# A change to a kernel

A Trainium2 kernel in raw Bass. Each change is traced through the code before it is run; then its result is given, and at the end why.

## The inputs

From the reference program:

~~~python
kernel_name = 'mk_seq_preln_d2_jaxref_r8_1abd85'
~~~

The reference program's inputs, by name, type and shape:

~~~text
L0_attn_z: float32 [2, 1024, 128]
L0_attn_wq: float32 [128, 64]
L0_attn_wk: float32 [128, 64]
L0_attn_wv: float32 [128, 64]
L0_attn_fcq_w: float32 [64, 1024]
L0_attn_fcq_b: float32 [1024]
L0_attn_fck_w: float32 [64, 1024]
L0_attn_fck_b: float32 [1024]
L0_attn_fcv_w: float32 [64, 1024]
L0_attn_fcv_b: float32 [1024]
L0_attn_fco_w: float32 [1024, 128]
L0_attn_fco_b: float32 [128]
L0_ffn_router_w: float32 [8, 128]
L0_ffn_up_proj: float32 [8, 128, 256]
L0_ffn_down_proj: float32 [8, 128, 128]
L1_attn_W_kv_down: float32 [128, 128]
L1_attn_W_k_up: float32 [128, 128]
L1_attn_W_v_up: float32 [128, 128]
L1_attn_W_q: float32 [128, 128]
L1_attn_W_q_rope: float32 [128, 32]
L1_attn_W_k_rope: float32 [128, 32]
L1_attn_W_o: float32 [128, 128]
L1_ffn_Wr1: float32 [128, 32]
L1_ffn_br1: float32 [32]
L1_ffn_Wr2: float32 [32, 8]
L1_ffn_br2: float32 [8]
L1_ffn_Ws1: float32 [128, 512]
L1_ffn_bs1: float32 [512]
L1_ffn_Ws2: float32 [512, 128]
L1_ffn_bs2: float32 [128]
L1_ffn_We1: float32 [8, 128, 512]
L1_ffn_be1: float32 [8, 512]
L1_ffn_We2: float32 [8, 512, 128]
L1_ffn_be2: float32 [8, 128]
~~~

## The kernel

This version passes the check below. Parts that the changes do not touch are left out, as marked.

~~~python
import numpy as np
from contextlib import ExitStack
import concourse.bass as bass
from concourse import mybir
F32 = mybir.dt.float32
F32R = mybir.dt.float32r
U32 = mybir.dt.uint32
ACT = mybir.ActivationFunctionType
ALU = mybir.AluOpType
AX = mybir.AxisListType
ds, ts = bass.ds, bass.ts
P = 128
E = 128
B, T = 2, 1024
N = B * T
NT = N // P
TT = T // P
BLK = 512
NBLK = N // BLK
TPB = BLK // P
# ... lines 21 to 25 left out
H1, D1, DR = 16, 8, 32
QUADS = H1 // 4
STEPS1 = B * QUADS
SCALE1 = float(D1 + DR) ** -0.5
# ... lines 30 to 36 left out
        ins = nc.vector.bn_stats(m.stats[:, t, :], m.x[:, t, :])
# ... lines 38 to 40 left out
        ins = nc.vector.bn_aggr(m.mv[:, t, :], m.stats[:, t, :])
# ... lines 42 to 52 left out
        at = TPB * j + t
        ins = nc.vector.tensor_scalar(m.xn[:, j % 2, t, :], m.x[:, at, :], m.mv[:, at, 0:1], m.rstd[:, at:at + 1],
                                      ALU.subtract, ALU.mult)
# ... lines 56 to 61 left out
        ins = nc.tensor.transpose(tr[j % 2][:, ts(t, P)], m.xn[:, j % 2, t, :], m.ident[:, :])
# ... lines 63 to 71 left out
        def sb(name, shape, dt=F32):
            return ctx.enter_context(nc.sbuf_tensor(name, shape, dt))
# ... lines 74 to 82 left out
        one = sb("one", [D0, 1])
# ... lines 84 to 96 left out
        def sem(name):
            return m.ctx.enter_context(nc.semaphore(name))
# ... lines 99 to 110 left out
        def product(a):
            return wc[:, a, 0:len(groups[a]) * (D0 + 1)].rearrange("p (h c) -> p h c", c=D0 + 1)
# ... lines 113 to 265 left out
    for kt in range(TT):
# ... lines 267 to 283 left out
RING = 3
def ring_of_pairs():
    tiles = [("UNIT", u) for u in range(len(in_psum(FIRST_UNITS)))]
# ... lines 287 to 289 left out
                tiles.append(("ST", 2 * TT * n + 2 * rest[0] + rest[1]))
            elif what == "UNIT" and rest[0] not in "rn":
                tiles.append(("UNIT", place(n, tuple(rest))))
    last = first_of(STEPS0)
    return tiles + [("UNIT", last), ("UNIT", last + 1)]
LAST_UNITS = [("l", 0), ("r", 0), ("n", 0), ("g", 0)]
def l0_attention(nc, m, d):
    with ExitStack() as ctx:
        def sb(name, shape, dt=F32):
            return ctx.enter_context(nc.sbuf_tensor(name, shape, dt))
        def sem(name):
            return m.ctx.enter_context(nc.semaphore(name))
        R2 = range(2)
        qq = [[sb(f"qq{a}{h}", [P, T], F32R) for h in R2] for a in R2]
        q2 = [[sb(f"q2_{a}{h}", [P, T], F32R) for h in R2] for a in R2]
        prob = [sb(f"prob{s}", [P, 2, T]) for s in range(4)]
        psum_k = [sb(f"psum_k{a}", [P, 2, T]) for a in R2]
        ut = sb("ut", [P, T])
# ... lines 308 to 313 left out
        mx = sb("mx", [P, 2, 2, TT])
        mmax = sb("mmax", [P, 2, TT])
        tcol = sb("tcol", [2 * TT, P])
        mrow = sb("mrow", [2 * TT, P], F32R)
        pv = ctx.enter_context(nc.psum_tensor("pv", [P, T], F32))
        pair = [ctx.enter_context(nc.psum_tensor(f"pair{i}", [P, 2, BLK], F32)) for i in range(RING)]
        tiles = ring_of_pairs()
        turn = {tile: i for i, tile in enumerate(tiles)}
        def buffer(kind, at):
            return pair[turn[(kind, at)] % RING]
        def await_buffer(pe, kind, at):
            i = turn[(kind, at)]
            if i >= RING:
                before, count = tiles[i - RING]
                pe.wait_ge(exp_done if before == "ST" else read, count + 1)
        cleared = sem("cleared")
        row_loaded, sums_moved, inv_ready = sem("row_loaded"), sem("sums_moved"), sem("inv_ready")
        filled, read = sem("work_filled"), sem("work_read")
        hi_done, mmax_ready = sem("hi_done"), sem("mmax_ready")
        st_filled, exp_done, pv_done, ut_ready = sem("st_filled"), sem("exp_done"), sem("pv_done"), sem("ut_ready")
        summed, norm_done = sem("summed"), sem("norm_done")
        block = ctx.enter_context(nc.Block())
        def batch(k):
            return T * (k // PAIRS)
# ... lines 338 to 405 left out
            def project(k, j, u):
                act.wait_ge(filled, u + 1)
                for h in R2:
                    head = 2 * (k % PAIRS) + h
                    nc.scalar.activation(qq[k % 2][h][:, ts(j, BLK)], buffer("UNIT", u)[:, h, :], ACT.Identity,
                                         bias=m.q_bias[:, head:head + 1]).then_inc(hi_done, 1)
            def keep_product(s, j):
                act.wait_ge(pv_done, 2 * TT * s + 2 * (TT - 1) + j + 1)
                if s:
                    act.wait_ge(norm_done, s)
                nc.scalar.copy(ut[:, ts(j, BLK)], pv[:, ts(j, BLK)]).then_inc(ut_ready, 1)
# ... lines 417 to 482 left out
            def run(units, base, done, ahead):
                seen = 0
                for kind, x in units:
                    unit(kind, x, base + seen, done if kind in "lrng" else ahead)
                    seen += kind not in "rn"
# ... lines 488 to 493 left out
        def _(pe):
# ... lines 495 to 529 left out
            def product(s, kt, j):
                pe.wait_ge(exp_done, 2 * TT * s + 2 * kt + j + 1)
                if kt == 0 and s:
                    pe.wait_ge(ut_ready, 2 * (s - 1) + j + 1)
                for h in R2:
                    ins = nc.tensor.matmul(pv[D0 * h:D0 * (h + 1), ts(j, BLK)], m.c_all[:, TT * (s // PAIRS) + kt, :],
                                           prob[kt % 4][:, h, ts(j, BLK)],
                                           start=(kt == 0), stop=(kt == TT - 1))
                ins.then_inc(pv_done, 1)
# ... lines 539 to 541 left out
            for n in range(STEPS0):
                for what, *rest in step_script(n):
# ... lines 544 to 550 left out
                    else:
# ... lines 552 to 557 left out
                        for h in R2:
                            buf = buffer("ST", at)[:, h, :]
# ... lines 560 to 572 left out
        def sem(name):
            return m.ctx.enter_context(nc.semaphore(name))
# ... lines 575 to 606 left out
def split_chunks(m):
    width = 9 * P
# ... lines 609 to 612 left out
        for at in range(0, size, width):
# ... lines 614 to 619 left out
def router(nc, m, d, layer, w_dram, w1_dram, b1_dram, b2_dram):
    L = str(layer)
    with ExitStack() as ctx:
        def sb(name, shape, dt=F32):
            return ctx.enter_context(nc.sbuf_tensor(name + "_r" + L, shape, dt))
        def sem(name):
            return m.ctx.enter_context(nc.semaphore(name + "_r" + L))
# ... lines 627 to 643 left out
        loaded, m.ln_step, m.std_ready = sem("loaded"), sem("ln_step"), sem("std_ready")
        xn_ready, transposed, xt_ready = sem("xn_ready"), sem("transposed"), sem("xt_ready")
        hid_filled, hid_ready, logits_done = sem("hid_filled"), sem("hid_ready"), sem("logits_done")
        step, shifted, exp_done, gate_ready = sem("step"), sem("shifted"), sem("exp_done"), sem("gate_ready")
# ... lines 648 to 682 left out
        def _(v):
            count = [0]
# ... lines 685 to 766 left out
        def _(pe):
            pe.wait_ge(loaded, 16 * n_loads)
            transpose_block(nc, pe, m, 0, tr, xn_ready, xt_ready, transposed)
            for j in range(NBLK):
# ... lines 771 to 779 left out
                src = m.xt_all if layer == 0 else hr
# ... lines 781 to 788 left out
def experts0(nc, m, d):
    with ExitStack() as ctx:
        def sb(name, shape, dt=F32):
            return ctx.enter_context(nc.sbuf_tensor(name, shape, dt))
        def pb(name, shape):
            return ctx.enter_context(nc.psum_tensor(name, shape, F32))
        def sem(name):
            return m.ctx.enter_context(nc.semaphore(name))
# ... lines 797 to 800 left out
        rest = [sb(f"hid0_rest{i}", [P, BLK], F32R) for i in range(R)]
# ... lines 802 to 814 left out
        def _(pe):
            with pe.Fori(0, NBLK) as j:
# ... lines 817 to 822 left out
                for e in range(NEXP):
                    if e >= 2:
                        pe.wait_ge(hid_done, NEXP * j + e - 1)
                    for half, h in ((0, h1), (1, h2)):
                        part = ts(half, P)
# ... lines 828 to 865 left out
        def _(v):
            with v.Fori(0, NBLK) as j:
                v.wait_ge(m.spread, 16 * (j + 1))
                for e in range(NEXP):
                    at = NEXP * j + e
# ... lines 871 to 882 left out
def l1_prologue(nc, m, d):
    with ExitStack() as ctx:
        def sb(name, shape, dt=F32):
            return ctx.enter_context(nc.sbuf_tensor(name, shape, dt))
        def pb(name, shape):
            return ctx.enter_context(nc.psum_tensor(name, shape, F32))
        def sem(name):
            return m.ctx.enter_context(nc.semaphore(name))
# ... lines 891 to 896 left out
        ca, cb, rot, low = ([sb(f"{n}{i}", [P, BLK]) for i in range(2)] for n in ("ca", "cb", "rot", "low"))
        hi = [sb(f"hi1_{i}", [P, BLK], F32R) for i in range(2)]
# ... lines 899 to 903 left out
        loaded, m.ln_step, m.std_ready = sem("loaded1"), sem("ln_step1"), sem("std_ready1")
# ... lines 905 to 908 left out
        cleared, m_ready = sem("v_cleared"), sem("m_ready")
# ... lines 910 to 919 left out
        def _(pool):
            nc.gpsimd.memset(v_rows, 0.0).then_inc(cleared, 1)
            pool.wait_ge(cleared, 1)
            nc.gpsimd.memset(v_rows[:, :, D1:D1 + 1], 1.0).then_inc(cleared, 1)
        @block.vector
        def _(v):
            layernorm_statistics(nc, v, m)
            def rotate(u):
# ... lines 928 to 932 left out
                nc.vector.tensor_tensor(cb[u % 2][:, :], rp[u % 2][1][:, :], cs[:, 1, pos], ALU.mult).then_inc(r_read, 1)
# ... lines 934 to 936 left out
            def pack(u):
                v.wait_ge(hi_ready, u + 1)
                _, dst, n = rotary[u % 2]
# ... lines 940 to 944 left out
            v.wait_ge(loaded, 16 * 8)
            v.wait_ge(cleared, 2)
            nc.vector.tensor_copy(m.identr[:, :], m.ident[:, :])
            nc.vector.tensor_copy(m.maskr[:, :, :], masks[:, :, :]).then_inc(m_ready, 1)
            for j in range(NBLK):
# ... lines 950 to 955 left out
                for t in range(TPB):
                    ins = nc.vector.tensor_copy(m.v_all[:, j // 2, :, TPB * (j % 2) + t, :, 0:D1],
                                                vp[:, t, :].rearrange("p (q g d) -> p q g d", q=QUADS, d=D1))
# ... lines 959 to 963 left out
        def _(act):
            deviation(nc, act, m)
            def copy_xt(j):
                act.wait_ge(transposed, j + 1)
                nc.scalar.copy(m.xt_all[:, ts(j, BLK)], tr[j % 2][:, :]).then_inc(xt_ready, 1)
            copy_xt(0)
            act.wait_ge(loaded, 16 * 8)
            for j in range(NBLK):
# ... lines 972 to 974 left out
                nc.scalar.copy(m.ck_all[:, ts(j, BLK)], ckp[:, :]).then_inc(ck_ready, 1)
                for u in (2 * j, 2 * j + 1):
# ... lines 977 to 980 left out
                    nc.scalar.activation(low[u % 2][:, :], rot[u % 2][:, :], ACT.Copy, scale=m.coef[:, c:c + 1])
                    nc.scalar.copy(hi[u % 2][:, :], rot[u % 2][:, :]).then_inc(hi_ready, 1)
        @block.tensor
        def _(pe):
            transpose_block(nc, pe, m, 0, tr, xn_ready, xt_ready, transposed)
            pe.wait_ge(loaded, 16 * 8)
            for j in range(NBLK):
# ... lines 988 to 992 left out
                nc.tensor.matmul(ckp[:, :], wkv[:, :], m.xt_all[:, ts(j, BLK)], start=True, stop=True
                                 ).then_inc(ck_filled, 1)
                for u in (2 * j, 2 * j + 1):
                    if u % 2:
                        pe.wait_ge(ck_ready, j + 1)
                        if j:
                            pe.wait_ge(v_read, j)
                        for t in range(TPB):
                            ins = nc.tensor.matmul(vp[:, t, :], m.ck_all[:, ts(TPB * j + t, P)], wv[:, :],
                                                   start=True, stop=True)
                        ins.then_inc(v_filled, 1)
                    if u >= 2:
                        pe.wait_ge(r_read, u - 1)
                    src, _, n = rotary[u % 2]
                    for s in range(2):
# ... lines 1008 to 1064 stand in the diff
            return ctx.enter_context(nc.sbuf_tensor(name, shape, dt))
        def sem(name):
            return m.ctx.enter_context(nc.semaphore(name))
        R2, R4 = range(2), range(4)
        HEAD = 3 * DR
# ... lines 1070 to 1367 stand in the diff
        at = [ctx.enter_context(nc.sbuf_tensor(f"at{i}", [P, BLK], F32)) for i in range(2)]
        tr = [ctx.enter_context(nc.psum_tensor(f"tr_o{i}", [P, BLK], F32)) for i in range(2)]
        out = [ctx.enter_context(nc.psum_tensor(f"out_o{i}", [P, TPB, E], F32)) for i in range(2)]
        def sem(name):
            return m.ctx.enter_context(nc.semaphore(name))
        loaded, transposed, at_ready, out_filled, added = (sem("wo_loaded"), sem("tr_o"), sem("at_ready"),
                                                           sem("out_filled"), sem("added_o"))
        block = ctx.enter_context(nc.Block())
        @block.sync
        def _(sp):
            sp.dma_start(wo[:, :], d["wo"]).then_inc(loaded, 16)
        @block.tensor
        def _(pe):
            pe.wait_ge(loaded, 16)
            for j in range(NBLK):
                if j >= 2:
                    pe.wait_ge(at_ready, j - 1)
                for t in range(TPB):
                    src = m.attn[:, TPB * j + t, :, :, :].rearrange("p a b c -> p (a b c)")
                    ins = nc.tensor.transpose(tr[j % 2][:, ts(t, P)], src, m.ident[:, :])
# ... lines 1388 to 1391 left out
                for t in range(TPB):
                    ins = nc.tensor.matmul(out[j % 2][:, t, :], at[j % 2][:, ts(t, P)], wo[:, :], start=True, stop=True)
                ins.then_inc(out_filled, 1)
        @block.scalar
        def _(act):
            for j in range(NBLK):
# ... lines 1398 to 1400 left out
                nc.scalar.copy(at[j % 2][:, :], tr[j % 2][:, :]).then_inc(at_ready, 1)
        @block.vector
        def _(v):
            for j in range(NBLK):
                v.wait_ge(out_filled, j + 1)
                xs = m.x[:, TPB * j:TPB * (j + 1), :]
                nc.vector.tensor_tensor(xs, out[j % 2][:, :, :], xs, ALU.add).then_inc(added, 1)
def experts1(nc, m, d):
    with ExitStack() as ctx:
        def sb(name, shape, dt=F32):
            return ctx.enter_context(nc.sbuf_tensor(name, shape, dt))
        def pb(name, shape):
            return ctx.enter_context(nc.psum_tensor(name, shape, F32))
        def sem(name):
            return m.ctx.enter_context(nc.semaphore(name))
# ... lines 1416 to 1419 left out
        rest = [sb(f"silu1_rest{i}", [P, BLK], F32R) for i in range(R)]
# ... lines 1421 to 1430 left out
        def rest_of(eng, engine, j, u):
            eng.wait_ge(lead_done, UNITS * j + u + 1)
# ... lines 1433 to 1506 left out
def build(nc, d):
    with ExitStack() as ctx:
        m = Mem()
        m.ctx = ctx
        def sb(name, shape, dt=F32):
            return ctx.enter_context(nc.sbuf_tensor(name, shape, dt))
        m.x = sb("x", [P, NT, E])
        m.ident = sb("ident", [P, P])
# ... lines 1515 to 1560 left out
        with ExitStack() as layer:
# ... lines 1562 to 1572 left out
            loaded = ctx.enter_context(nc.semaphore("biases1_loaded"))
# ... lines 1574 to 1581 left out
def kernel(**inputs):
# ... lines 1583 to 1610 left out
        for at, rest in ((2, row // 32 == 1), (4, row // 32 == 2),
                         (6, row % 32 // 8 == 1), (8, row % 32 // 8 == 2)):
# ... lines 1613 to 1619 left out
    wq, wk, wv = i["L0_attn_wq"], i["L0_attn_wk"], i["L0_attn_wv"]
# ... lines 1621 to 1659 left out
    ins, feed = {}, {}
# ... lines 1661 to 1663 left out
        ins[name] = nc.dram_tensor("in_" + name, a.shape, _mybir.dt.float32, kind="ExternalInput").ap()
# ... lines 1665 to 1672 left out
~~~

## The check

Each version is built for the chip and then run in the instruction-level simulator with its race detector on. The run must end, and the outputs must be finite and agree with the reference within bounds. A version can fail by a data race, a semaphore race, a deadlock, NaN or inf, wrong values, a read of memory that it has not written, or a refusal by the build. The simulator fills memory that was never written with NaN and refuses most reads of bytes that still belong to an earlier tile. The race detector takes semaphore waits and drains, with what follows from them, as order. Queue order serves between TensorE's matmuls and transposes, except in the row-tile case below; on another engine it does not order a compute instruction's write after an earlier compute instruction's read, whatever the distance. It also counts as data races, when nothing orders them, two engines on one PSUM bank and 32-partition quadrant, reads included; two matmuls from different row tiles of one tiling mode into one bank and quadrant; and two Pool instructions in which different Q7 cores both read or both write the same 16 partitions, the cores being counted from each operand's start partition. A wait on an engine's compute instruction covers its earlier compute instructions. Most reads of SBUF or PSUM bytes last written under another tensor's name are refused, padding included.

## Change 1, to the kernel above

~~~diff
--- before.py
+++ after.py
@@ -1008,57 +1008,62 @@
                         ins = nc.tensor.matmul(rp[u % 2][s][:, :], wrope[:, 2 * n + s, :], src[:, ts(j, BLK)],
                                                start=True, stop=True)
                     ins.then_inc(r_filled, 1)
-def s_pieces():
+def s_width(t):
+    return (t + 1) * P
+EARLY1 = [("e", t, pair) for t in range(TPB) for pair in range(2)]
+def late_of(pair):
+    return [("s", t, 2 * pair + h) for h in range(2) for t in range(TPB, TT)] + [("m", pair, 0)]
+def units1(k_next, k_project, k_done):
+    left = [[("k", 0, 0)] * k_project, [("q", 0, 0)] * k_project, [("t", 0, 0)] * k_done]
     out = []
-    for t in range(TT):
-        width = (t + 1) * P
-        if width <= BLK:
-            out.append((t, 0, width, True))
-        else:
-            out += [(t, 0, BLK, False), (t, BLK, width - BLK, True)]
+    for i, unit in enumerate(EARLY1 * k_next or left[2]):
+        out.append(unit)
+        if k_next and i in (1, 3, 5):
+            out += left[(i - 1) // 2]
+    if k_next:
+        out += late_of(0) + late_of(1)
     return out
-PIECES = s_pieces()
-EARLY = [u for u in range(len(PIECES)) if PIECES[u][0] < TPB]
-LATE = [u for u in range(len(PIECES)) if PIECES[u][0] >= TPB]
-def s_early(first, last):
-    return [("s", g, u) for g in range(4) for u in EARLY][first:last]
-def s_late():
-    out = [("s", g, u) for g in range(4) for u in LATE]
-    for g in range(3):
-        out.insert(len(LATE) * (g + 1) + 2 + g, ("m", g, 0))
-    return out + [("m", 3, 0)]
-PROJ1 = [("k", 0, 0), ("q", 0, 0), ("k", 0, 1), ("q", 0, 1)]
-START1 = PROJ1 + s_early(0, None) + PROJ1 + s_late()
-NEXT1 = (PROJ1[:1] + s_early(0, 2) + PROJ1[1:2] + s_early(2, 8) + PROJ1[2:3] + s_early(8, 10) + PROJ1[3:]
-         + s_early(10, None) + s_late())
-FINISH1 = [("t", 0, 0), ("t", 0, 1)]
-FULL1 = FINISH1 + NEXT1
-AT_TILE = [8, 8, 8, 8, 7, 7, 6, 5]
-def before_last_projection(units, seen):
-    same = [i for i in range(seen) if units[i][0] == units[seen][0]]
-    return same[-1] if same else None
-def quads_ahead(units, seen):
-    kind = units[seen][0]
-    return 1 + (kind in "kq" and not (units is START1 and seen < len(PROJ1)))
-def script1(units):
-    left, out = list(units), []
+START1 = [("k", 0, 0), ("q", 0, 0), ("k", 1, 0), ("q", 1, 0)] + units1(True, False, False)
+def units_of1(n):
+    return units1(n + 1 < STEPS1, n + 2 < STEPS1, n > 0)
+AT_TILE = [6, 6, 5, 5, 4, 3, 0, 0]
+def q_pieces(kt):
+    lo = P * kt
+    return [(lo, BLK), (BLK, T)] if lo < BLK else [(lo, T)]
+def script1(n):
+    left, out = units_of1(n), []
     for kt in range(TT):
         parts = [("ST", kt, g) for g in range(4)]
         if kt:
-            parts += [("PV", kt - 1, n) for n in range(len(q_pieces(kt - 1)))]
-        for n, part in enumerate(parts):
+            parts += [("PV", kt - 1, x) for x in range(len(q_pieces(kt - 1)))]
+        elif n:
+            parts.append(("PV", -1, 0))
+        for x, part in enumerate(parts):
             out.append(part)
-            for _ in range(AT_TILE[kt] * (n + 1) // len(parts) - AT_TILE[kt] * n // len(parts)):
-                if left:
+            for _ in range(AT_TILE[kt] * (x + 1) // len(parts) - AT_TILE[kt] * x // len(parts)):
+                if left and (kt or n + 1 < STEPS1):
                     out.append(("UNIT",) + left.pop(0))
-    out.append(("PV", TT - 1, 0))
     return out + [("UNIT",) + u for u in left]
-def units_before1(n):
-    at_0 = len(START1)
-    return at_0 if isinstance(n, int) and n == 0 else at_0 + len(NEXT1) + len(FULL1) * (n - 1)
-def q_pieces(kt):
-    lo = P * kt
-    return [(lo, BLK), (BLK, T)] if lo < BLK else [(lo, T)]
+def first_of1(n):
+    return len(START1) + sum(len(units_of1(s)) for s in range(n))
+def place1(n, unit):
+    if n < 0:
+        return START1.index(unit)
+    return first_of1(n) + units_of1(n).index(unit)
+def ring_of_pairs1():
+    tiles = [("UNIT", u) for u in range(len(START1))]
+    for n in range(STEPS1):
+        for what, *rest in script1(n):
+            if what == "ST":
+                tiles.append(("ST", 4 * (TT * n + rest[0]) + rest[1]))
+            elif what == "UNIT":
+                tiles.append(("UNIT", place1(n, tuple(rest))))
+    return tiles + [("UNIT", first_of1(STEPS1))]
+def projected_by(k, kind):
+    return place1(-1, (kind, k, 0)) if k < 2 else place1(k - 2, (kind, 0, 0))
+ROPE_FILLS = [k for k in range(STEPS1) if k % QUADS < 2]
+def rope_fills(k):
+    return len([f for f in ROPE_FILLS if f <= k])
 def l1_attention(nc, m, d):
     with ExitStack() as ctx:
         def sb(name, shape, dt=F32):
@@ -1070,298 +1075,271 @@
         ROW = HEAD + 3 * D1
         kk = [sb(f"l1_kk{a}", [P, 4, T], F32R) for a in R2]
         qq = [sb(f"l1_qq{a}", [P, 4, T], F32R) for a in R2]
-        wk, wq = sb("l1_wk", [P, P]), sb("l1_wq", [P, P])
-        val = [sb(f"l1_v{a}", [P, TT, 4, 32]) for a in R2]
         prob = [sb(f"l1_prob{s}", [P, 4, T]) for s in R2]
         low = [sb(f"l1_low{i}", [P, BLK]) for i in R2]
         hi = [sb(f"l1_hi{i}", [P, BLK], F32R) for i in R2]
         head = [sb(f"l1_head{s}", [P, T], F32R) for s in R2]
         ut = sb("l1_ut", [P, T])
-        mx = sb("l1_mx", [P, 4, TT, 2])
-        mmax = sb("l1_mmax", [P, 4, TT])
-        negm = sb("l1_negm", [P, 4, TT])
-        mrow = [sb(f"l1_mrow{g}", [TT, P], F32R) for g in R4]
-        rs = sb("l1_rs", [P, 2, TPB, 4])
-        st = [ctx.enter_context(nc.psum_tensor(f"l1_st{h}", [P, T], F32)) for h in R2]
+        mx = sb("l1_mx", [P, 4, TT])
+        mrow = [sb(f"l1_mrow{pair}", [2 * TT, P], F32R) for pair in R2]
+        rs = sb("l1_rs", [P, TT, 4])
         pv = ctx.enter_context(nc.psum_tensor("l1_pv", [P, T], F32))
-        work = [ctx.enter_context(nc.psum_tensor(f"l1_work{h}", [P, BLK], F32)) for h in R2]
-        start_work = work + [st[h][:, ts(j, BLK)] for h in R2 for j in R2]
-        cleared = sem("cleared1")
-        w_loaded = sem("l1_w_loaded")
-        val_loaded, rope_copied = [sem(f"val_loaded{a}") for a in R2], sem("rope_copied")
-        rope_loaded, k_loaded, q_loaded = ([[sem(f"{name}_loaded{a}{j}") for j in R2] for a in R2]
-                                           for name in ("rope", "k", "q"))
-        row_loaded = [sem(f"row_loaded1{g}") for g in R4]
-        filled, read, halves = sem("work_filled1"), sem("work_read1"), sem("halves")
-        negm_ready, mmax_ready, rs_ready = sem("negm_ready1"), sem("mmax_ready1"), sem("rs_ready")
+        pair = [ctx.enter_context(nc.psum_tensor(f"l1_pair{i}", [P, T], F32)) for i in range(RING)]
+        tiles = ring_of_pairs1()
+        turn = {tile: i for i, tile in enumerate(tiles)}
+        project_units = {projected_by(k, kind): 4 * k + 2 * (kind == "q") + 2 for k in range(STEPS1) for kind in "kq"}
+        evict_units = [u for u in range(first_of1(STEPS1) + 1) if u not in project_units]
+        read_count = {u: i + 1 for i, u in enumerate(evict_units)}
+        cleared, rope_copied, pv_cleared = sem("cleared1"), sem("rope_copied"), sem("pv_cleared1")
+        rope_loaded, heads_loaded = ([sem(f"{name}_loaded1{j}") for j in R2] for name in ("rope", "heads"))
+        row_loaded = [sem(f"row_loaded1{x}") for x in R2]
+        filled, read, halves, headed = sem("work_filled1"), sem("work_read1"), sem("halves"), sem("headed")
+        rs_ready = sem("rs_ready")
         st_filled, exp_done, pv_done, ut_ready = sem("st_filled1"), sem("exp_done1"), sem("pv_done1"), sem("ut_ready1")
         block = ctx.enter_context(nc.Block())
-        def steps(eng, step):
-            step(0, 0, True, False)
-            with eng.Fori(0, (STEPS1 - 2) // 2) as i:
-                step(2 * i + 1, 1, False, False)
-                step(2 * i + 2, 0, False, False)
-            step(STEPS1 - 1, 1, False, True)
-        def units_of(first, last):
-            return NEXT1 if first else FINISH1 if last else FULL1
-        def at_unit(first, last, kind, j):
-            return [u[0] == kind and u[2] == j for u in units_of(first, last)].index(True)
-        def even_of(first, par):
-            return (len(START1) + (0 if first else len(NEXT1) + (1 + par) * len(FULL1))) % 2
+        def batch(k):
+            return T * (k // QUADS)
+        def buffer(kind, at):
+            return pair[turn[(kind, at)] % RING]
+        def await_buffer(pe, kind, at):
+            i = turn[(kind, at)]
+            if i >= RING:
+                before, count = tiles[i - RING]
+                if before == "ST":
+                    pe.wait_ge(exp_done, count + 1)
+                elif count in project_units:
+                    pe.wait_ge(halves, project_units[count])
+                else:
+                    pe.wait_ge(read, read_count[count])
         @block.sync
         def _(sp):
-            v_steps = m.v_all[:, :, :, :, :, :].rearrange("p b q t g d -> p (b q t g) d")
-            def load_weights(k):
-                sp.dma_start(wk[:, :], m.wk_all[:, k % QUADS, :]).then_inc(w_loaded, 16)
-                sp.dma_start(wq[:, :], m.wq_all[:, k % QUADS, :]).then_inc(w_loaded, 16)
-            def load_values(k, par):
-                sp.dma_start(val[par][:, :, :, 0:2 * D1].rearrange("p t g d -> p (t g) d"),
-                             v_steps[:, ds(TT * 4 * k, TT * 4), :]
-                             ).then_inc(val_loaded[par], 16)
-            def load_rows(k, par, j):
-                load_heads(par, j)
-                load_rope(k, par, j)
-            def load_heads(par, j):
+            def load_heads(k, j):
                 half = ts(j, BLK)
-                for dst, src, loaded in ((kk, head[0], k_loaded), (qq, head[1], q_loaded)):
+                if k:
+                    sp.wait_ge(heads_loaded[j], 128 * k)
+                sp.wait_ge(headed, 4 * k + 2 + j + 1)
+                for dst, src in ((kk, head[0]), (qq, head[1])):
                     for h in R4:
-                        sp.dma_start(dst[par][HEAD:P, h, half].bitcast(F32),
-                                     src[32 * h:32 * (h + 1), half].bitcast(F32)).then_inc(loaded[par][j], 16)
-            def load_rope(k, par, j):
-                sp.dma_start(qq[par][0:HEAD, :, ts(j, BLK)].bitcast(F32),
-                             m.qr[0:HEAD, ds(T * (k // QUADS % B) + BLK * j, BLK)].unsqueeze(1)
-                             .to_broadcast([HEAD, 4, BLK]).bitcast(F32)).then_inc(rope_loaded[par][j], 16)
-            def max_rows(par, units, base):
-                seen = 0
-                for kind, g, j in units:
-                    if kind == "m":
-                        sp.wait_ge(read, base + seen + 1)
-                        sp.dma_start(qq[par][ROW:ROW + 1, g, :].bitcast(F32), mrow[g][:, :].bitcast(F32)
-                                     ).then_inc(row_loaded[g], 16)
-                    seen += 1
-            load_weights(0)
-            load_rope(0, 0, 0)
-            load_rope(0, 0, 1)
-            sp.wait_ge(read, len(PROJ1) // 2)
-            load_heads(0, 0)
-            sp.wait_ge(read, len(PROJ1))
-            load_heads(0, 1)
-            load_weights(1)
-            sp.wait_ge(read, START1.index(("m", 0, 0)) - len(LATE) - 2)
-            load_weights(2)
-            load_rows(1, 1, 0)
-            sp.wait_ge(cleared, 2)
-            load_values(0, 0)
-            max_rows(0, START1, 0)
-            def step(n, par, first, last):
-                if not last:
-                    base, units = units_before1(n), units_of(first, last)
-                    if not first:
-                        sp.wait_ge(pv_done, TT * n)
-                    load_rows(n + 1, 1 - par, 1)
-                    load_values(n + 1, 1 - par)
-                    sp.wait_ge(read, base + units.index(("q", 0, 1)) + 1)
+                        sp.dma_start(dst[k % 2][HEAD:P, h, half].bitcast(F32),
+                                     src[32 * h:32 * (h + 1), half].bitcast(F32)).then_inc(heads_loaded[j], 16)
+            def load_rope(k, j):
+                sp.dma_start(qq[k % 2][0:HEAD, :, ts(j, BLK)].bitcast(F32),
+                             m.qr[0:HEAD, ds(batch(k) + BLK * j, BLK)].unsqueeze(1)
+                             .to_broadcast([HEAD, 4, BLK]).bitcast(F32)).then_inc(rope_loaded[j], 16)
+            def max_rows(k, x):
+                sp.wait_ge(read, read_count[place1(k - 1, ("m", x, 0))])
+                sp.dma_start(qq[k % 2][ROW:ROW + 1, 2 * x:2 * x + 2, :].bitcast(F32), mrow[x][:, :].bitcast(F32)
+                             ).then_inc(row_loaded[x], 16)
+            for k in R2:
+                for j in R2:
+                    load_rope(k, j)
+                    sp.wait_ge(rope_loaded[j], 16 * (k + 1))
+            for k in R2:
+                for j in R2:
+                    load_heads(k, j)
+            for x in R2:
+                max_rows(0, x)
+            for n in range(STEPS1):
+                if n + 2 < STEPS1:
                     sp.wait_ge(st_filled, 4 * (TT * n + TPB))
-                    load_rows(n + 2, par, 0)
-                    load_weights(n + 3)
-                    max_rows(1 - par, units, base)
-            steps(sp, step)
-            sp.wait_ge(w_loaded, 32 * (STEPS1 + 2))
-            sp.wait_ge(rope_loaded[0][0], 16 * (STEPS1 // 2 + 1))
-            sp.wait_ge(k_loaded[0][0], 64 * (STEPS1 // 2 + 1))
-            sp.wait_ge(q_loaded[0][0], 64 * (STEPS1 // 2 + 1))
+                    if n + 2 in ROPE_FILLS:
+                        load_rope(n + 2, 0)
+                    load_heads(n + 2, 0)
+                if n + 1 < STEPS1:
+                    for x in R2:
+                        max_rows(n + 1, x)
+                if n + 2 < STEPS1:
+                    sp.wait_ge(st_filled, 4 * TT * (n + 1))
+                    if n + 2 in ROPE_FILLS:
+                        load_rope(n + 2, 1)
+                    load_heads(n + 2, 1)
+            for j in R2:
+                sp.wait_ge(rope_loaded[j], 16 * len(ROPE_FILLS))
+                sp.wait_ge(heads_loaded[j], 128 * STEPS1)
+            for x in R2:
+                sp.wait_ge(row_loaded[x], 16 * STEPS1)
         @block.scalar
         def _(act):
-            def run(n, par, todo, base, even, first, units, work=work):
-                seen = 0
-                for what, kind, *rest in todo:
-                    if what == "UNIT":
-                        j = rest[1]
-                        if kind in "kq":
-                            act.wait_ge(filled, base + seen + 1)
-                            back = before_last_projection(units, seen)
-                            if back is not None:
-                                act.wait_ge(read, base + back + 1)
-                            elif not (isinstance(base, int) and base == 0):
-                                act.wait_ge(read, base)
-                            b = kind == "q"
-                            buf = work[(even + seen) % len(work)]
-                            c = 6 + 2 * (kind == "q")
-                            one = m.coef[:, 10:11] if kind == "k" else m.coef[:, 11:12]
-                            nc.scalar.activation(low[b][:, :], buf[:, :], ACT.Identity, scale=m.coef[:, c:c + 1], bias=one)
-                            nc.scalar.copy(hi[b][:, :], buf[:, :]).then_inc(halves, 1)
-                        seen += 1
-                    elif what == "ST":
-                        kt, g = kind, rest[0]
-                        act.wait_ge(st_filled, 4 * (TT * n + kt) + g + 1)
-                        if not (first and kt < 2):
-                            act.wait_ge(pv_done, TT * n + kt - 1)
-                        nc.scalar.activation(prob[kt % 2][:, g, P * kt:T], st[g % 2][:, P * kt:T], ACT.Exp,
-                                             scale=SCALE1).then_inc(exp_done, 1)
+            def project(k, kind, u):
+                act.wait_ge(filled, u + 1)
+                c = 6 + 2 * (kind == "q")
+                one = m.coef[:, 10:11] if kind == "k" else m.coef[:, 11:12]
+                for j in R2:
+                    v = 4 * k + 2 * (kind == "q") + j
+                    if v >= 2:
+                        act.wait_ge(headed, v - 1)
+                    src = buffer("UNIT", u)[:, ts(j, BLK)]
+                    nc.scalar.activation(low[v % 2][:, :], src, ACT.Identity, scale=m.coef[:, c:c + 1], bias=one)
+                    nc.scalar.copy(hi[v % 2][:, :], src).then_inc(halves, 1)
+            def keep_product(k):
+                act.wait_ge(pv_done, TT * (k + 1))
+                if k:
+                    act.wait_ge(read, read_count[place1(k, ("t", 0, 0))])
+                nc.scalar.copy(ut[:, :], pv[:, :]).then_inc(ut_ready, 1)
             for g in R4:
                 nc.scalar.copy(kk[0][0:HEAD, g, 0:BLK], m.kr[0:HEAD, 0:BLK].bitcast(F32)).then_inc(rope_copied, 1)
-            run(-1, 1, [("UNIT",) + u for u in START1], 0, 0, True, START1, start_work)
-            def step(n, par, first, last):
-                units = units_of(first, last)
-                run(n, par, script1(units), units_before1(n), even_of(first, par), first, units)
-                act.wait_ge(pv_done, TT * (n + 1))
-                if not first:
-                    act.wait_ge(read, units_before1(n) + at_unit(first, last, "t", 1) + 1)
-                nc.scalar.copy(ut[:, :], pv[:, :]).then_inc(ut_ready, 1)
-            steps(act, step)
+            for u, (kind, x, _) in enumerate(START1):
+                if kind in "kq":
+                    project(x, kind, u)
+            for n in range(STEPS1):
+                for what, *rest in script1(n):
+                    if what == "UNIT":
+                        if rest[0] in "kq":
+                            project(n + 2, rest[0], place1(n, tuple(rest)))
+                    elif what == "PV":
+                        if rest[0] < 0:
+                            keep_product(n - 1)
+                    else:
+                        kt, g = rest
+                        at = 4 * (TT * n + kt) + g
+                        act.wait_ge(st_filled, at + 1)
+                        if TT * n + kt >= 2:
+                            act.wait_ge(pv_done, TT * n + kt - 1)
+                        nc.scalar.activation(prob[kt % 2][:, g, P * kt:T], buffer("ST", at)[:, P * kt:T], ACT.Exp,
+                                             scale=SCALE1).then_inc(exp_done, 1)
+            keep_product(STEPS1 - 1)
         @block.gpsimd
         def _(pool):
-            nc.gpsimd.memset(mx[:, :, :, :], -3e38).then_inc(cleared, 1)
+            def copy_rope(k, j):
+                for g in R4:
+                    nc.gpsimd.tensor_copy(kk[k % 2][0:HEAD, g, ts(j, BLK)],
+                                          m.kr[0:HEAD, ds(batch(k) + BLK * j, BLK)].bitcast(F32)
+                                          ).then_inc(rope_copied, 1)
             pool.wait_ge(rope_copied, 4)
-            def copy_rope(k, par, j):
-                for g in R4:
-                    nc.gpsimd.tensor_copy(kk[par][0:HEAD, g, ts(j, BLK)],
-                                          m.kr[0:HEAD, ds(T * (k // QUADS % B) + BLK * j, BLK)].bitcast(F32)
-                                          ).then_inc(rope_copied, 1)
-            copy_rope(0, 0, 1)
-            for a in R2:
-                ins = nc.gpsimd.memset(val[a][:, :, :, 2 * D1:], 0.0)
-            ins.then_inc(cleared, 1)
-            copy_rope(1, 1, 0)
-            def step(n, par, first, last):
-                if not last:
-                    if not first:
-                        pool.wait_ge(st_filled, 4 * TT * n)
-                    copy_rope(n + 1, 1 - par, 1)
+            copy_rope(0, 1)
+            copy_rope(1, 0)
+            copy_rope(1, 1)
+            for n in range(STEPS1):
+                if n + 2 in ROPE_FILLS:
                     pool.wait_ge(st_filled, 4 * (TT * n + TPB))
-                    copy_rope(n + 2, par, 0)
-            steps(pool, step)
+                    copy_rope(n + 2, 0)
+                    pool.wait_ge(st_filled, 4 * TT * (n + 1))
+                    copy_rope(n + 2, 1)
         @block.vector
         def _(v):
-            def combine(g, k, u_last):
-                v.wait_ge(read, u_last + 1)
-                nc.vector.tensor_tensor(mmax[:, g, :], mx[:, g, :, 0], mx[:, g, :, 1], ALU.max).then_inc(mmax_ready, 1)
-                v.wait_ge(mmax_ready, 4 * k + g + 1)
-                nc.vector.tensor_scalar(negm[:, g, :], mmax[:, g, :], -1.0, None, ALU.mult).then_inc(negm_ready, 1)
-            def run(n, par, units, base, even, work=work):
-                seen = 0
-                for kind, g, j in units:
-                    u, buf = base + seen, work[(even + seen) % len(work)]
-                    if kind in "kq":
-                        k = n + quads_ahead(units, seen)
-                        c, b = 6 + 2 * (kind == "q"), kind == "q"
-                        v.wait_ge(halves, 4 * k + 2 * j + (kind == "q") + 1)
-                        if not (isinstance(k, int) and k == 0):
-                            loaded = (k_loaded if kind == "k" else q_loaded)[1 - par]
-                            v.wait_ge(loaded[j], 64 * ((k - 1) // 2 + 1))
-                        nc.vector.scalar_tensor_tensor(head[kind == "q"][:, ts(j, BLK)], hi[b][:, :].bitcast(F32),
-                                                       m.coef[:, c + 1:c + 2], low[b][:, :], ALU.mult, ALU.add
-                                                       ).then_inc(read, 1)
-                    elif kind == "s":
-                        t, key, width, diagonal = PIECES[j]
-                        v.wait_ge(filled, u + 1)
-                        nc.vector.reduce_max(mx[:, g, t, (key > 0):(key > 0) + 1], buf[:, 0:width], AX.X
-                                             ).then_inc(read, 1)
-                        if j == len(PIECES) - 1:
-                            combine(g, n + 1, u)
-                    elif kind == "m":
-                        k = n + 1
-                        if not (isinstance(k, int) and k == 0):
-                            v.wait_ge(row_loaded[g], 16 * k)
-                        v.wait_ge(filled, u + 1)
-                        nc.vector.tensor_copy(mrow[g][:, :], buf[0:TT, 0:P]).then_inc(read, 1)
-                    else:
-                        k = n - 1
-                        v.wait_ge(filled, u + 1)
-                        parts = buf[:, :].rearrange("p (t g c) -> p t g c", t=TPB, g=4)
-                        nc.vector.reciprocal(rs[:, j, :, :], parts[:, :, :, D1]).then_inc(rs_ready, 1)
-                        v.wait_ge(rs_ready, 2 * k + j + 1)
-                        nc.vector.tensor_tensor(m.attn[:, ds(TT * (k // QUADS) + TPB * j, TPB), k % QUADS, :, :],
-                                                parts[:, :, :, 0:D1],
-                                                rs[:, j, :, :].unsqueeze(3).to_broadcast([P, TPB, 4, D1]),
-                                                ALU.mult).then_inc(read, 1)
-                    seen += 1
-            v.wait_ge(cleared, 1)
-            run(-1, 1, START1, 0, 0, start_work)
-            def step(n, par, first, last):
-                run(n, par, units_of(first, last), units_before1(n), even_of(first, par))
-            steps(v, step)
-            run(STEPS1, 0, FINISH1, units_before1(STEPS1 - 1) + 2, even_of(False, 1))
+            def put_head(k, kind):
+                c = 6 + 2 * (kind == "q")
+                for j in R2:
+                    at = 4 * k + 2 * (kind == "q") + j
+                    v.wait_ge(halves, at + 1)
+                    if k:
+                        v.wait_ge(heads_loaded[j], 128 * k)
+                    nc.vector.scalar_tensor_tensor(head[kind == "q"][:, ts(j, BLK)], hi[at % 2][:, :].bitcast(F32),
+                                                   m.coef[:, c + 1:c + 2], low[at % 2][:, :], ALU.mult, ALU.add
+                                                   ).then_inc(headed, 1)
+            def unit(kind, a, b, u, n):
+                if kind in "kq":
+                    put_head(a if n < 0 else n + 2, kind)
+                    return
+                buf = buffer("UNIT", u)
+                v.wait_ge(filled, u + 1)
+                if kind == "e":
+                    nc.vector.reduce_max(mx[:, 2 * b:2 * b + 2, a],
+                                         buf[:, :].rearrange("p (h n) -> p h n", h=2)[:, :, 0:s_width(a)], AX.X
+                                         ).then_inc(read, 1)
+                elif kind == "s":
+                    nc.vector.reduce_max(mx[:, b, a:a + 1], buf[:, 0:s_width(a)], AX.X).then_inc(read, 1)
+                elif kind == "m":
+                    if n + 1:
+                        v.wait_ge(row_loaded[a], 16 * (n + 1))
+                    nc.vector.tensor_scalar(mrow[a][:, :], buf[0:2 * TT, 0:P], -1.0, None, ALU.mult).then_inc(read, 1)
+                else:
+                    k = n - 1
+                    parts = buf[:, :].rearrange("p (t g c) -> p t g c", t=TT, g=4)
+                    nc.vector.reciprocal(rs[:, :, :], parts[:, :, :, D1]).then_inc(rs_ready, 1)
+                    v.wait_ge(rs_ready, k + 1)
+                    nc.vector.tensor_tensor(m.attn[:, ds(TT * (k // QUADS), TT), k % QUADS, :, :], parts[:, :, :, 0:D1],
+                                            rs[:, :, :].unsqueeze(3).to_broadcast([P, TT, 4, D1]),
+                                            ALU.mult).then_inc(read, 1)
+            nc.vector.memset(pv[:, :], 0.0).then_inc(pv_cleared, 1)
+            for u, (kind, a, b) in enumerate(START1):
+                unit(kind, a, b, u, -1)
+            for n in range(STEPS1):
+                for kind, a, b in units_of1(n):
+                    unit(kind, a, b, place1(n, (kind, a, b)), n)
+            unit("t", 0, 0, first_of1(STEPS1), STEPS1)
         @block.tensor
         def _(pe):
-            def unit(kind, g, j, u, buf, par, k, turns):
-                if not (isinstance(u, int) and u < turns):
-                    pe.wait_ge(read, u - turns + 1)
+            def score(out, k, g, t, width):
+                nc.tensor.matmul(out[:, 0:min(width, BLK)], qq[k % 2][:, g, ts(t, P)],
+                                 kk[k % 2][:, g, 0:min(width, BLK)], start=True, stop=(width > BLK))
+                if width > BLK:
+                    nc.tensor.matmul(out[:, BLK:width], qq[k % 2][:, g, ts(t, P)], kk[k % 2][:, g, BLK:width],
+                                     start=True, stop=False)
+                return nc.tensor.matmul(out[:, width - P:width], m.identr[:, :], m.maskr[:, 0, :], start=False, stop=True)
+            def unit(kind, a, b, u, n):
+                buf = buffer("UNIT", u)
+                await_buffer(pe, "UNIT", u)
                 if kind in "kq":
-                    w, src = (wk, m.ck_all) if kind == "k" else (wq, m.xt_all)
-                    if kind == "k" and j == 0:
-                        pe.wait_ge(w_loaded, 32 * (k + 1))
-                    ins = nc.tensor.matmul(buf[:, :], w[:, :], src[:, ds(T * (k // QUADS % B) + BLK * j, BLK)],
-                                           start=True, stop=True)
+                    k = a if n < 0 else n + 2
+                    w, src = (m.wk_all, m.ck_all) if kind == "k" else (m.wq_all, m.xt_all)
+                    for j in R2:
+                        ins = nc.tensor.matmul(buf[:, ts(j, BLK)], w[:, k % QUADS, :], src[:, ds(batch(k) + BLK * j, BLK)],
+                                               start=True, stop=True)
+                elif kind == "e":
+                    k = n + 1
+                    if a == 0 and b == 0:
+                        pe.wait_ge(rope_loaded[0], 16 * rope_fills(k))
+                        pe.wait_ge(rope_copied, 8 * rope_fills(k) - 4)
+                        pe.wait_ge(heads_loaded[0], 128 * (k + 1))
+                    for h in R2:
+                        ins = score(buf[:, ts(h, BLK)], k, 2 * b + h, a, s_width(a))
                 elif kind == "s":
-                    half = PIECES[j][0] >= TPB
-                    if j in (EARLY[0], LATE[0]):
-                        pe.wait_ge(rope_copied, 8 * k + 4 * half + g + 1)
-                        if g == 0:
-                            pe.wait_ge(rope_loaded[par][half], 16 * (k // 2 + 1))
-                            pe.wait_ge(k_loaded[par][half], 64 * (k // 2 + 1))
-                            pe.wait_ge(q_loaded[par][half], 64 * (k // 2 + 1))
-                    t, key, width, diagonal = PIECES[j]
-                    ins = nc.tensor.matmul(buf[:, 0:width], qq[par][:, g, ts(t, P)], kk[par][:, g, key:key + width],
-                                           start=True, stop=not diagonal)
-                    if diagonal:
-                        ins = nc.tensor.matmul(buf[:, width - P:width], m.identr[:, :], m.maskr[:, 0, :],
-                                               start=False, stop=True)
+                    k = n + 1
+                    if a == TPB and b == 0:
+                        pe.wait_ge(rope_loaded[1], 16 * rope_fills(k))
+                        pe.wait_ge(rope_copied, 8 * rope_fills(k))
+                        pe.wait_ge(heads_loaded[1], 128 * (k + 1))
+                    ins = score(buf, k, b, a, s_width(a))
                 elif kind == "m":
-                    pe.wait_ge(negm_ready, 4 * k + g + 1)
-                    ins = nc.tensor.matmul(buf[0:TT, 0:P], negm[:, g, :], m.ident[:, :], start=True, stop=True)
+                    pe.wait_ge(read, read_count[place1(n, ("s", TT - 1, 2 * a + 1))])
+                    ins = nc.tensor.matmul(buf[0:2 * TT, 0:P], mx[:, 2 * a:2 * a + 2, :].rearrange("p h t -> p (h t)"),
+                                           m.ident[:, :], start=True, stop=True)
                 else:
-                    pe.wait_ge(ut_ready, k + 1)
-                    for t in range(TPB):
-                        ins = nc.tensor.transpose(buf[:, ts(t, P)], ut[:, ts(TPB * j + t, P)], m.ident[:, :])
+                    pe.wait_ge(ut_ready, n)
+                    for t in range(TT):
+                        ins = nc.tensor.transpose(buf[:, ts(t, P)], ut[:, ts(t, P)], m.ident[:, :])
                 ins.then_inc(filled, 1)
-            def run(n, par, todo, base, even, first, units, work=work):
-                seen = 0
-                for what, *rest in todo:
+            def product(k, kt, piece):
+                if piece == 0:
+                    pe.wait_ge(exp_done, 4 * (TT * k + kt + 1))
+                    if kt == 0:
+                        if k:
+                            pe.wait_ge(ut_ready, k)
+                        else:
+                            pe.wait_ge(pv_cleared, 1)
+                lo, hi_ = q_pieces(kt)[piece]
+                for g in R4:
+                    ins = nc.tensor.matmul(pv[32 * g:32 * g + 2 * D1, lo:hi_],
+                                           m.v_all[:, k // QUADS, k % QUADS, kt, g, :], prob[kt % 2][:, g, lo:hi_],
+                                           start=(kt == 0), stop=(kt == TT - 1 or (kt == 3 and lo < BLK)))
+                if piece == len(q_pieces(kt)) - 1:
+                    ins.then_inc(pv_done, 1)
+            for u, (kind, a, b) in enumerate(START1):
+                unit(kind, a, b, u, -1)
+            for n in range(STEPS1):
+                for what, *rest in script1(n):
                     if what == "UNIT":
-                        kind, g, j = rest
-                        k = n - 1 if kind == "t" else n + quads_ahead(units, seen)
-                        unit(kind, g, j, base + seen, work[(even + seen) % len(work)], 1 - par, k, len(work))
-                        seen += 1
-                    elif what == "ST":
+                        unit(*rest, place1(n, tuple(rest)), n)
+                    elif what == "PV":
+                        kt, piece = rest
+                        product(n if kt >= 0 else n - 1, kt % TT, piece)
+                    else:
                         kt, g = rest
                         at = 4 * (TT * n + kt) + g
-                        if not (first and kt == 0 and g < 2):
-                            pe.wait_ge(exp_done, at - 1)
-                        if kt == 0:
-                            pe.wait_ge(row_loaded[g], 16 * (n + 1))
-                        buf = st[g % 2]
-                        pieces = q_pieces(kt)
-                        for n_piece, (lo, hi_) in enumerate(pieces):
-                            ins = nc.tensor.matmul(buf[:, lo:hi_], kk[par][:, g, ts(kt, P)], qq[par][:, g, lo:hi_],
-                                                   start=True, stop=(n_piece > 0))
-                            if n_piece == 0:
+                        if kt == 0 and g % 2 == 0:
+                            pe.wait_ge(row_loaded[g // 2], 16 * (n + 1))
+                        await_buffer(pe, "ST", at)
+                        buf = buffer("ST", at)
+                        for x, (lo, hi_) in enumerate(q_pieces(kt)):
+                            ins = nc.tensor.matmul(buf[:, lo:hi_], kk[n % 2][:, g, ts(kt, P)], qq[n % 2][:, g, lo:hi_],
+                                                   start=True, stop=(x > 0))
+                            if x == 0:
                                 ins = nc.tensor.matmul(buf[:, lo:lo + P], m.identr[:, :], m.maskr[:, 1, :],
                                                        start=False, stop=True)
                         ins.then_inc(st_filled, 1)
-                    else:
-                        kt, piece = rest
-                        if piece == 0:
-                            pe.wait_ge(exp_done, 4 * (TT * n + kt + 1))
-                        if kt == 0 and piece == 0:
-                            pe.wait_ge(val_loaded[par], 16 * (n // 2 + 1))
-                            if not first:
-                                pe.wait_ge(ut_ready, n)
-                        lo, hi_ = q_pieces(kt)[piece]
-                        for g in R4:
-                            ins = nc.tensor.matmul(pv[32 * g:32 * (g + 1), lo:hi_], val[par][:, kt, g, :],
-                                                   prob[kt % 2][:, g, lo:hi_], start=(kt == 0),
-                                                   stop=(kt == TT - 1 or (kt == 3 and lo < BLK)))
-                        if piece == len(q_pieces(kt)) - 1:
-                            ins.then_inc(pv_done, 1)
-            run(-1, 1, [("UNIT",) + u for u in START1], 0, 0, True, START1, start_work)
-            pe.wait_ge(read, len(START1))
-            def step(n, par, first, last):
-                units = units_of(first, last)
-                run(n, par, script1(units), units_before1(n), even_of(first, par), first, units)
-            steps(pe, step)
-            run(STEPS1, 0, [("UNIT",) + u for u in FINISH1], units_before1(STEPS1 - 1) + 2, even_of(False, 1), False,
-                FINISH1)
+            product(STEPS1 - 1, TT - 1, 0)
+            unit("t", 0, 0, first_of1(STEPS1), STEPS1)
 def l1_output(nc, m, d):
     with ExitStack() as ctx:
         wo = ctx.enter_context(nc.sbuf_tensor("wo", [P, E], F32))
~~~

### Trace

1. Hunks in order.
- Script helpers: `PIECES`, `NEXT1`, `FULL1` give way to `units1`, `units_of1`, `place1`, `ring_of_pairs1`, `rope_fills`; the runtime `Fori` becomes a static loop over 8 steps.
- Allocation: `wk`, `wq`, `val`, `mmax`, `negm` and two `mrow` tiles go; `mx` becomes [P,4,8]; PSUM is `pv` plus three `l1_pair` tiles.
- Sync: heads, rope and max-row DMAs get semaphores `heads_loaded[j]`, `rope_loaded[j]`, `row_loaded[x]`.
- Scalar: `project`, `keep_product`, exponentials from the ring.
- Pool: rope copies only for k = 0,1,4,5; both memsets go.
- Vector: `pv` memset, `put_head`, one merged "t" unit, negation in the "m" unit.
- Tensor: weights and values are read from `m.wk_all`, `m.wq_all`, `m.v_all`; PV outputs cover 16 partitions per head.

2. Space. `pv` is 4 KiB, two banks; three pairs take six; all eight banks are used and no more. SBUF shrinks by `val` (8 KiB), the weight tiles and more.

3. Script counts. `units_of1(n)` in the middle is 8 e + k + q + t + 18 late = 29, and `AT_TILE` sums to 29. Order: e0 e1 k e2 e3 q e4 e5 t e6 e7, then s and m. n=0 has 28, n=6 has 27, n=7 only t. Six go out in kt=0, so t falls in kt=1, after `("PV", -1, 0)`. For n=7 the guard `(kt or n + 1 < STEPS1)` also holds t to kt=1. All units within a list are distinct, so `index` is exact. Vector walks the same order, so `read_count` matches its increments.

4. Ring. Can a tile be refilled early? `await_buffer` looks three tiles back: ST waits `exp_done`, k/q waits `halves` at 4k+2·(q)+2, the rest wait `read`. START1: unit 3 waits on unit 0, `halves` >= 2, which is both of its copies. Tile order equals PE order, the final t included. Each tile has its own two banks, so no two engines share a bank without order.

5. Projection chain. Act for half v waits `headed` >= v-1, which frees `low[v%2]` and `hi[v%2]`. Vector waits `halves` >= at+1 and, for k>0, `heads_loaded[j]` >= 128k before rewriting `head`. Sync waits `headed` >= 4k+3+j, then issues 8 DMAs of 16 = 128. For k=0, j=0 that is 3, reached by the first q half. For k=1, Vector waits 128, already coming. The next group is issued only after `heads_loaded[j]` >= 128k, so full totals alone meet the waits.

6. Could this chain deadlock in a middle step, n=3? The PE begins ST0 e0 ST1 e1 ST2 k ST3 e2 PV(-1) e3 q. Act's project(5,k) has v=20 and needs `headed` >= 19, done in step 2. Vector needs `heads_loaded[1]` >= 640, from load (4,1), issued once `st_filled` >= 96, the end of step 2. e3 waits for the k halves, which need nothing later. Act's `keep_product(2)` needs `pv_done` >= 24, and the PE issues that product before e3. The cycle does not close on itself.

7. Overwriting kk and qq. `load_heads(n+2, 0)` waits `st_filled` >= 4(8n+4). Later ST tiles read only columns from 512 up of `kk[n%2]` and `qq[n%2]`, and all maxima for k=n were done in step n-1. The second half waits `4 * TT * (n + 1)`. The row-120 DMA for k=n+1 goes after the heads of n+1 and after the m unit, whose `filled` wait covers every score matmul of that pair. At n=6 sync has no step wait, but n=5 ended with `st_filled` >= 192, covering step 5's reads of buffer 1.

8. Rope reuse. k=2,3 share batch 0 with k=0,1, and 6,7 share with 4,5, in the same buffers. `rope_copied`: Act gives 4, Pool waits for 4, then 8, 12, 16. PE waits for k=1 are 12 and 16; k=4 gives fills 3, so 20 and 24, which Pool reaches at n=2; k=5 gives 28 and 32. `rope_loaded[0]` reaches 48 before the n=3 DMA, because the PE waits on it at e0 of step 3 and sync waits for a later `st_filled`. `rope_loaded[1]` is likewise waited on at the first s unit in kt=1. No mixed increments.

9. Maxima. Does the lost -3e38 memset leave holes in `mx`? The e units write t=0..3 for two heads at a time, s units write t=4..7 for each head. All 32 columns are written before m reads, and m waits `read` for ("s",7,2a+1). The next overwrite follows Vector's `filled` wait on m. `mrow` is [16,128] in (h,t) order, and the destination is 1×2×1024, 2048 elements in the same order. The rewrite waits `row_loaded[a]` >= 16(n+1). Negating after the transpose keeps the value.

10. Score matmuls. For width 640 the first 512 columns start and stop, then 512:640 starts and the mask adds at 512:640. Each output stays in one bank. For widths up to 512 the single matmul leaves its group open for the mask. Causal pieces of ST cover P·kt to T, exactly what the exponential reads.

11. Values and `pv`. Does Act read unwritten partitions? `pv[32 * g:32 * g + 2 * D1` leaves rows 16..31 of each quadrant unwritten by matmul, while `nc.scalar.copy(ut[:, :], pv[:, :])` reads them. `nc.vector.memset(pv[:, :], 0.0)` wrote them, and the first product waits `pv_cleared`. The PSUM page of the Trainium skill says inactive partitions of a written quadrant keep their data, so they stay zero. `m.v_all` ends in a 16-wide dimension, since the old DMA filled `val[..., 0:2*D1]` from it; its ones column D1 was the normaliser there. The operand is fp32 by that same unconverted DMA, like `prob`.

12. `prob` and `ut`. Exp for kt waits `pv_done` >= 8n+kt-1, the product two tiles back; at n, kt=1 that is 8n, issued in kt=0. `product(k, 0)` waits `ut_ready` >= k. `keep_product(k)` waits for t of step k, which read the previous `ut`. The last t waits `ut_ready` >= 8, from the closing `keep_product(STEPS1 - 1)`. `rs` is rewritten one step later: the PE has meanwhile waited for `read` of the old t in the ring, and Vector waits for the PE, so the write follows the earlier read. Within t, `rs_ready` >= k+1 orders the read after the reciprocal.

13. t layout: 8 transposes put (t, g, c) in 8·4·32 = 1024 columns; `parts[..., D1]` is the sum and `attn` takes [P,8,4,8]. VectorE has one PSUM input and one SBUF input, both allowed.

14. The helpers for layer 0 are left out, so whether they share a module name changed here is not visible; the printed layer-0 lines use `place`, `first_of` and `step_script`, none redefined.

15. Weighing. No printed line yields a race, cycle or wrong count. The riskiest new access is Act's full read of `pv`, with half of each quadrant never written by a matmul; the memset with `pv_cleared` closes it. The next is the reuse of rope rows for k=2,3,6,7, closed by the batch grouping. The forecast is a pass, with remaining doubt on hidden helpers and the two-head row DMA.

Verdict before the run: it passes the check (chance of passing: 84 in 100).

### Result

The version passed the check.

## Why change 1 passed

A near version deadlocked:

~~~text
DeadlockException: Deadlock detected!
simulate(): machine quiescent with 31 timeline(s) still parked — deadlock:
  core 0 I-11618: parked on SemWait { wait: SyncWait { sync_type: semaphore, id: 204, ant_name: Some("ut_ready1"), wait_mode: sem_ge_imm, wait_value: Some(7), wait_reg: None }, receive_overhead_ns: 29 }
  core 0 I-11819: parked on SemWait { wait: SyncWait { sync_type: semaphore, id: 97, ant_name: Some("barrier_Pool_Activation_PE_DVE_SP_release"), wait_mode: sem_ge_imm, wait_value: Some(1), wait_reg: None }, receive_overhead_ns: 0 }
[cut]
~~~

From that version to this one:

~~~diff
--- before.py
+++ after.py
@@ -1042,5 +1042,5 @@
             out.append(part)
             for _ in range(AT_TILE[kt] * (x + 1) // len(parts) - AT_TILE[kt] * x // len(parts)):
-                if left:
+                if left and (kt or n + 1 < STEPS1):
                     out.append(("UNIT",) + left.pop(0))
     return out + [("UNIT",) + u for u in left]
~~~

The easiest break was the last step's transpose. `units_of1(7)` holds only `("t", 0, 0)`. With `if left:` alone, `AT_TILE[0] = 6` over five parts pops one unit after the first `ST`, ahead of `("PV", -1, 0)`. TensorE then meets `pe.wait_ge(ut_ready, n)` with n = 7. The seventh increment comes from `keep_product(6)`, which waits `pv_done` >= 56; the 56th comes from `product(6, 7, 0)`, which stands later on the same TensorE queue. The wait can never be met. The message names exactly this wait: `ut_ready1`, value 7.

The clause `(kt or n + 1 < STEPS1)` keeps units out of kt = 0 in step 7, so "t" follows the first `ST` of kt = 1, after the carried product. Earlier steps need no such guard: six units go out in kt = 0, while "t" is ninth in steps 1 to 5 and seventh in step 6. Step 0 has none.

The rule comes from the code: instructions on one queue are met in order, so a wait must not precede the instruction its increment depends on. The message confirms the wait and value. That the same cycle would stop a chip follows from the code, but is not run.

The trace in hindsight. The forecast was right. Step 3 decided it: it placed "t" after `("PV", -1, 0)` and named the guard for n = 7. It did not tie this to `ut_ready` >= 7 and `pv_done` >= 56, and step 6 tested for a cycle only at n = 3, where the guard changes nothing.

Step 9 is false in "All 32 columns are written before m reads": `late_of(0)` puts its "m" before the "s" units of heads 2 and 3, so at the first "m" of a step the eight columns of heads 2 and 3 for t = 4 to 7 are not yet written in that step; its own pair's 16 are, and it reads only those.

The pass settles the doubts about the two-head row DMA and the left-out layer-0 helpers, as far as the simulator goes. Step 14 rested on left-out lines.

To carry over. When a software-pipelined script carries the previous step's last product into the next step, work out the unit placement for the short final step too, and check that no unit waiting on that product's result is issued before it on the same queue.
